# Multi-group cross-attention with query, key, value and output projections

A Trainium2 kernel in raw Bass, and a series of changes to it. Each change is traced through the code, then its result is given.

`project_context` runs 24 projection runs that turn the context into keys and values: the sync queue loads raw pieces, the scalar and vector queues split them into HI and LO float32r parts, and the tensor queue sums three products of parts per pair of pieces. Its k blocks and v tiles go through two-deep PSUM and SBUF buffers to DRAM. `attend` then processes 80 units (16 batches times 5 blocks of 4 heads) in a software pipeline of slots with 8 steps each; in one slot different units are at their query, score, log-sum-exp, value and output stages. Each token group has its own softmax, whose maximum and log-sum enter the transposed scores as extra rows of `qpack` and `kpack`. The engines run separate queues, and semaphore counts order all sharing of buffers between them.

## The inputs

The reference program's inputs, by name, type and shape:

~~~text
x: float32 [16, 512, 640]
ctx_2048: float32 [16, 512, 1024]
L0_xattn_to_q_w: float32 [640, 640]
L0_xattn_to_k_w: float32 [1024, 640]
L0_xattn_to_v_w: float32 [1024, 640]
L0_xattn_to_k_object_w: float32 [1024, 640]
L0_xattn_to_v_object_w: float32 [1024, 640]
L0_xattn_to_k_others_w: float32 [1024, 640]
L0_xattn_to_v_others_w: float32 [1024, 640]
L0_xattn_to_k_ip_w: float32 [1024, 640]
L0_xattn_to_v_ip_w: float32 [1024, 640]
L0_xattn_to_out_w: float32 [640, 640]
L0_xattn_to_out_b: float32 [640]
~~~

## The kernel

This version passes the check below.

~~~python
from contextlib import ExitStack
import concourse.bass as bass
from concourse import mybir
ALU = mybir.AluOpType
ACT = mybir.ActivationFunctionType
AX_X = mybir.AxisListType.X
F32 = mybir.dt.float32
F32R = mybir.dt.float32r
BF16 = mybir.dt.bfloat16
BATCH = 16
TOK = 512
CH = 640
CTX = 1024
HD = 32
P = 128
QC = CH // P
CC = CTX // P
HPU = P // HD
N_TXT, N_OBJ, N_OTH = 77, 4, 4
SMALL = N_TXT + N_OBJ + N_OTH
N_IP = TOK - SMALL
REST = P - SMALL
GROUPS = 4
SCALE = float(HD) ** -0.5
HI, LO = 0, 1
PASSES = ((HI, HI), (HI, LO), (LO, HI))
IPN = TOK - SMALL + 1
TXT_B = 4
REST_B = 8
N_TXT_RUNS = BATCH // TXT_B
N_REST_RUNS = BATCH // REST_B
RUN_OBJ = N_TXT_RUNS
RUN_OTH = RUN_OBJ + 1
RUN_REST = RUN_OTH + 1
RUN_IP = RUN_REST + N_REST_RUNS
RUNS = RUN_IP + BATCH
RAW = 4
WS = 3
def v_tiles(n):
    return [(a, min(P, n - a)) for a in range(0, n, P)]
def wait(eng, sem, value):
    if isinstance(value, int) and value <= 0:
        return
    eng.wait_ge(sem, value)
def project_context(nc, d):
    with ExitStack() as ctx:
        def sb(name, shape, dt):
            return ctx.enter_context(nc.sbuf_tensor(name, shape, dt))
        def sem(name):
            return ctx.enter_context(nc.semaphore(name))
        w = sb("w_split", [P, WS, 2, CC, CH], F32R)
        c = sb("ctx_split", [P, 2, 2, CC, IPN], F32R)
        raw = sb("raw", [P, RAW, CH], F32)
        k_out = sb("k_out", [P, 2, 2, TOK], F32R)
        v_out = sb("v_out", [P, 2, CH], F32)
        k_ps = ctx.enter_context(nc.psum_tensor("k_ps", [P, 2, 512], F32))
        v_ps = ctx.enter_context(nc.psum_tensor("v_ps", [P, 2, 2, 512], F32))
        raw_in = [sem(f"raw_in{r}") for r in range(RAW)]
        piece_hi = sem("piece_hi")
        piece_lo = sem("piece_lo")
        k_acc = sem("k_acc")
        k_hi = sem("k_hi")
        k_lo = sem("k_lo")
        v_acc = sem("v_acc")
        v_sb = sem("v_sb")
        k_stored = [sem(f"k_stored{r}") for r in range(2)]
        v_stored = [sem(f"v_stored{r}") for r in range(2)]
        W_ORDER = [("k_txt", 0, -1), ("v_txt", 1, -1), ("k_obj", 2, 0), ("v_obj", 0, RUN_OBJ - 1),
                   ("k_oth", 1, RUN_OBJ - 1), ("v_oth", 2, RUN_OBJ), ("k_ip", 0, RUN_OBJ), ("v_ip", 1, RUN_OTH)]
        SLOT = {name: slot for name, slot, _ in W_ORDER}
        def group_of(run):
            return ("txt" if run < RUN_OBJ else "obj" if run < RUN_OTH else "oth" if run < RUN_REST else
                    "rest" if run < RUN_IP else "ip")
        def width(run):
            return {"txt": TXT_B * N_TXT, "obj": BATCH * N_OBJ, "oth": BATCH * N_OTH, "rest": REST_B * REST,
                    "ip": IPN}[group_of(run)]
        def k_blocks(run):
            return 0 if group_of(run) == "rest" else QC
        def tiles(run):
            if group_of(run) == "ip":
                return [(P * (t + 1) - SMALL + 1, P) for t in range(TOK // P - 1)]
            return v_tiles(width(run))
        k_base, v_base, lots = [0], [0], []
        for run in range(RUNS):
            k_base.append(k_base[-1] + k_blocks(run))
            v_base.append(v_base[-1] + len(tiles(run)))
        lots += [("w", "k_txt"), ("c", 0), ("w", "v_txt")]
        for run in range(RUNS - 1):
            lots += [("c", run + 1)] + [("w", name) for name, _, after in W_ORDER if after == run]
        LOT = {lot: n for n, lot in enumerate(lots)}
        def pieces_upto(kind, which):
            return CC * (LOT[(kind, which)] + 1)
        def ready(run):
            need = [pieces_upto("c", run)]
            g = "ip" if group_of(run) == "rest" else group_of(run)
            need += [pieces_upto("w", f"v_{g}")] + [pieces_upto("w", f"k_{g}")] * (k_blocks(run) > 0)
            return max(need)
        PER_TURN = 2
        TURNS = (BATCH - PER_TURN) // PER_TURN
        D_PIECE, D_K, D_V = PER_TURN * CC, PER_TURN * QC, PER_TURN * len(tiles(RUN_IP))
        def ctx_src(run0, i, n):
            g, rows = group_of(run0), slice(n * P, (n + 1) * P)
            if g == "ip":
                return d["ctxT"][run0 - RUN_IP + PER_TURN * i, rows, TOK - IPN:TOK]
            if g == "txt":
                return d["ctxT_txt"][rows, run0 * width(0):(run0 + 1) * width(0)]
            if g == "rest":
                return d["ctxT_rest"][rows, (run0 - RUN_REST) * width(run0):(run0 - RUN_REST + 1) * width(run0)]
            return d[f"ctxT_{g}"][rows, :]
        def in_turns(eng, one_run):
            for run in range(RUN_IP):
                one_run(run, 0)
            with eng.Fori(0, TURNS) as i:
                for run in range(RUN_IP, RUN_IP + PER_TURN):
                    one_run(run, i)
            for run in range(RUNS - PER_TURN, RUNS):
                one_run(run, 0)
        block = ctx.enter_context(nc.Block())
        @block.sync
        def _(sp):
            def load(k0, i, src):
                wait(sp, piece_lo, k0 - RAW + 1 + D_PIECE * i)
                sp.dma_start(raw[:, k0 % RAW, 0:src.shape[-1]], src).then_inc(raw_in[k0 % RAW], 16)
            def load_w(name):
                for n in range(CC):
                    load(CC * LOT[("w", name)] + n, 0, d[name][n * P:(n + 1) * P, :])
            load_w("k_txt")
            for n in range(CC):
                load(CC * LOT[("c", 0)] + n, 0, ctx_src(0, 0, n))
            load_w("v_txt")
            def store_k(run0, i, m):
                k0, g, n = k_base[run0] + m, group_of(run0), width(run0)
                wait(sp, k_lo, k0 + 1 + D_K * i)
                for part in (HI, LO):
                    rows = slice(m * P, (m + 1) * P)
                    if g == "ip":
                        dst = d["kT"][run0 - RUN_IP + PER_TURN * i, part, rows, SMALL:TOK]
                        src = k_out[:, k0 % 2, part, 1:n]
                    else:
                        at, size = {"txt": (0, N_TXT), "obj": (N_TXT, N_OBJ), "oth": (N_TXT + N_OBJ, N_OTH)}[g]
                        b0 = TXT_B * run0 if g == "txt" else 0
                        dst = d["kT"][b0:b0 + n // size, part, rows, at:at + size].rearrange("b p t -> p b t")
                        src = k_out[:, k0 % 2, part, 0:n].rearrange("p (b t) -> p b t", t=size)
                    sp.dma_start(dst, src.bitcast(F32)).then_inc(k_stored[k0 % 2], 16)
            def store_v(run0, i, t):
                v0, g, (a, rows) = v_base[run0] + t, group_of(run0), tiles(run0)[t]
                if g == "ip":
                    dst = d["v_ip_rows"][run0 - RUN_IP + PER_TURN * i, t * P:(t + 1) * P, :]
                else:
                    a += {"txt": run0, "rest": run0 - RUN_REST}.get(g, 0) * width(run0)
                    dst = d[f"v_{g}_rows"][a:a + rows, :]
                wait(sp, v_sb, v0 + 1 + D_V * i)
                sp.dma_start(dst, v_out[0:rows, v0 % 2, :]).then_inc(v_stored[v0 % 2], 16)
            def one_run(run0, i):
                blocks = k_blocks(run0)
                for n in range(CC):
                    if run0 < RUNS - 1:
                        load(CC * LOT[("c", run0 + 1)] + n, i, ctx_src(run0 + 1, i, n))
                    if n < blocks:
                        store_k(run0, i, n)
                    elif n - blocks < len(tiles(run0)):
                        store_v(run0, i, n - blocks)
                for name, _, after in W_ORDER:
                    if after == run0:
                        load_w(name)
            in_turns(sp, one_run)
            for r in range(2):
                sp.wait_ge(k_stored[r], 32 * ((k_base[RUNS] - r + 1) // 2))
                sp.wait_ge(v_stored[r], 16 * ((v_base[RUNS] - r + 1) // 2))
        @block.scalar
        def _(act):
            def split_hi(k0, i, dst, n):
                wait(act, raw_in[k0 % RAW], 16 * (k0 // RAW + 1) + 16 * (D_PIECE // RAW) * i)
                nc.scalar.activation(dst, raw[:, k0 % RAW, 0:n], ACT.Copy).then_inc(piece_hi, 1)
            def split_ctx(run0, i, n):
                if n == 0:
                    wait(act, v_acc, v_base[max(run0 - 1, 0)] + D_V * i)
                split_hi(CC * LOT[("c", run0)] + n, i, c[:, run0 % 2, HI, n, 0:width(run0)], width(run0))
            def split_w(name, after):
                wait(act, v_acc, v_base[after + 1])
                for n in range(CC):
                    split_hi(CC * LOT[("w", name)] + n, 0, w[:, SLOT[name], HI, n, :], CH)
            split_w("k_txt", -1)
            for n in range(CC):
                split_ctx(0, 0, n)
            split_w("v_txt", -1)
            def keep_k(run0, i, m):
                k0, n = k_base[run0] + m, width(run0)
                wait(act, k_acc, k0 + 1 + D_K * i)
                wait(act, k_stored[k0 % 2], 32 * (k0 // 2) + 16 * D_K * i)
                nc.scalar.activation(k_out[:, k0 % 2, HI, 0:n], k_ps[:, k0 % 2, 0:n], ACT.Copy).then_inc(k_hi, 1)
            def keep_v(run0, i, t):
                v0, rows = v_base[run0] + t, tiles(run0)[t][1]
                wait(act, v_acc, v0 + 1 + D_V * i)
                wait(act, v_stored[v0 % 2], 16 * (v0 // 2) + 8 * D_V * i)
                nc.scalar.activation(v_out[0:rows, v0 % 2, :].rearrange("p (a n) -> p a n", a=2),
                                     v_ps[0:rows, v0 % 2, :, 0:CH // 2], ACT.Copy).then_inc(v_sb, 1)
            def one_run(run0, i):
                blocks = k_blocks(run0)
                for n in range(CC):
                    if run0 < RUNS - 1:
                        split_ctx(run0 + 1, i, n)
                    if n < blocks:
                        keep_k(run0, i, n)
                    elif n - blocks < len(tiles(run0)):
                        keep_v(run0, i, n - blocks)
                for name, _, after in W_ORDER:
                    if after == run0:
                        split_w(name, after)
            in_turns(act, one_run)
        @block.vector
        def _(dve):
            def split_lo(k0, i, hi, lo, n):
                wait(dve, piece_hi, k0 + 1 + D_PIECE * i)
                nc.vector.tensor_tensor(lo, raw[:, k0 % RAW, 0:n], hi.bitcast(F32), ALU.subtract).then_inc(piece_lo, 1)
            def split_ctx(run0, i, n):
                b, wd = run0 % 2, width(run0)
                split_lo(CC * LOT[("c", run0)] + n, i, c[:, b, HI, n, 0:wd], c[:, b, LO, n, 0:wd], wd)
            def split_w(name):
                s = SLOT[name]
                for n in range(CC):
                    split_lo(CC * LOT[("w", name)] + n, 0, w[:, s, HI, n, :], w[:, s, LO, n, :], CH)
            split_w("k_txt")
            for n in range(CC):
                split_ctx(0, 0, n)
            split_w("v_txt")
            def keep_k(run0, i, m):
                k0, n = k_base[run0] + m, width(run0)
                wait(dve, k_hi, k0 + 1 + D_K * i)
                nc.vector.tensor_tensor(k_out[:, k0 % 2, LO, 0:n], k_ps[:, k0 % 2, 0:n],
                                        k_out[:, k0 % 2, HI, 0:n].bitcast(F32), ALU.subtract).then_inc(k_lo, 1)
            def one_run(run0, i):
                for n in range(CC):
                    if run0 < RUNS - 1:
                        split_ctx(run0 + 1, i, n)
                    if n < k_blocks(run0):
                        keep_k(run0, i, n)
                for name, _, after in W_ORDER:
                    if after == run0:
                        split_w(name)
            in_turns(dve, one_run)
        @block.tensor
        def _(pe):
            def one_run(run0, i):
                g, n, b = group_of(run0), width(run0), run0 % 2
                wg = "ip" if g == "rest" else g
                wait(pe, piece_lo, ready(run0) + D_PIECE * i)
                for m in range(k_blocks(run0)):
                    k0, s = k_base[run0] + m, SLOT[f"k_{wg}"]
                    wait(pe, k_lo, k0 - 1 + D_K * i)
                    for q in range(CC):
                        for z, (pw, px) in enumerate(PASSES):
                            last = nc.tensor.matmul(k_ps[:, k0 % 2, 0:n], w[:, s, pw, q, m * P:(m + 1) * P],
                                                    c[:, b, px, q, 0:n], start=(q == 0 and z == 0),
                                                    stop=(q == CC - 1 and z == len(PASSES) - 1))
                    last.then_inc(k_acc, 1)
                s = SLOT[f"v_{wg}"]
                for t, (a, rows) in enumerate(tiles(run0)):
                    v0 = v_base[run0] + t
                    wait(pe, v_sb, v0 - 1 + D_V * i)
                    for half in range(2):
                        for q in range(CC):
                            for z, (px, pw) in enumerate(PASSES):
                                last = nc.tensor.matmul(
                                    v_ps[0:rows, v0 % 2, half, 0:CH // 2], c[:, b, px, q, a:a + rows],
                                    w[:, s, pw, q, half * (CH // 2):(half + 1) * (CH // 2)],
                                    start=(q == 0 and z == 0), stop=(q == CC - 1 and z == len(PASSES) - 1))
                    last.then_inc(v_acc, 1)
            in_turns(pe, one_run)
UNITS = BATCH * QC
RING = 3
LOOP = RING * QC
STEPS = 8
QT = TOK // P
KT = TOK // P
PAIRS = HPU * QT // 2
ITEMS = HPU * KT
PR = 8
XR = 3
ROWS_S = 3 * HD
ROWS_ST = ROWS_S + 2 * GROUPS
BLOCKS = ((HI, HI), (LO, HI), (HI, LO))
IP = GROUPS - 1
LAST_LAG = 5
def attend(nc, d):
    with ExitStack() as ctx:
        def sb(name, shape, dt):
            return ctx.enter_context(nc.sbuf_tensor(name, shape, dt))
        def psum(name, shape):
            return ctx.enter_context(nc.psum_tensor(name, shape, F32))
        def sem(name):
            return ctx.enter_context(nc.semaphore(name))
        wq = sb("wq", [P, 2, QC, CH], F32R)
        wo = sb("wo", [P, 2, QC, CH], F32R)
        xraw = sb("xraw", [P, XR, CH], F32)
        xs = sb("xs", [P, 2, QC, TOK], F32R)
        q_out = sb("q_out", [P, 2, TOK], F32R)
        qpack = sb("qpack", [P, RING, HPU, TOK], F32R)
        kpack = sb("kpack", [P, RING, HPU, TOK], F32R)
        group_rows = sb("group_rows", [P, TOK], F32)
        vt = sb("vt", [P, RING, KT, P], F32)
        small = sb("small", [P, HPU * QT, SMALL], F32)
        negmax = sb("negmax", [P, RING, QT, GROUPS, HPU], F32)
        sums = sb("sums", [P, RING, QT, GROUPS, HPU], F32)
        logs = sb("logs", [P, QT, GROUPS, HPU], F32)
        neglse = sb("neglse", [P, QT, GROUPS, HPU], F32)
        neglse2 = sb("neglse2", [P, QT, 2, GROUPS, HPU], F32R)
        lse_rows = sb("lse_rows", [2 * GROUPS * HPU, TOK], F32R)
        unused = sb("unused", [P, 2, 2, N_IP], BF16)
        probs = sb("probs", [P, PR, TOK], F32)
        heads = sb("heads", [P, RING, 2, TOK], F32R)
        acc = sb("acc", [P, QC, TOK], F32)
        ident = sb("ident", [P, P], F32)
        bias = sb("bias", [P, QC], F32)
        s_ps = psum("s_ps", [P, 2, 2, 512])
        st_ps = psum("st_ps", [P, 2, 512])
        o_ps = psum("o_ps", [P, 512])
        m_ps = psum("m_ps", [P, 512])
        const_in = sem("const_in")
        raw_in = [sem(f"raw2_in{r}") for r in range(XR)]
        x_hi, x_lo = sem("x_hi"), sem("x_lo")
        rows_set = sem("rows_set")
        q_acc, q_hi, q_lo = sem("q_acc"), sem("q_hi"), sem("q_lo")
        q_packed = [sem(f"q_packed{r}") for r in range(RING)]
        k_packed = [sem(f"k_packed{r}") for r in range(RING)]
        v_in = [sem(f"v_in{r}") for r in range(RING)]
        s_done = sem("s_done")
        s_max = sem("s_max")
        s_exp = sem("s_exp")
        row_max = sem("row_max")
        sm_sub = sem("sm_sub")
        sm_exp = sem("sm_exp")
        sm_sum = sem("sm_sum")
        ln_done = sem("ln_done")
        lse_step = sem("lse_step")
        lse_t = sem("lse_t")
        lse_sb = sem("lse_sb")
        lse_packed = [sem(f"lse_packed{r}") for r in range(RING)]
        st_done = sem("st_done")
        p_done = sem("p_done")
        pv_done = sem("pv_done")
        o_hi, o_lo = sem("o_hi"), sem("o_lo")
        y_done = sem("y_done")
        y_added = sem("y_added")
        res_in = [sem(f"res_in{c}") for c in range(QC)]
        y_out = [sem(f"y_out{c}") for c in range(QC)]
        def count(per, k, i, more=0):
            return per * k + more + per * LOOP * i
        def use(k, i):
            return k // RING + 1 + (LOOP // RING) * i
        def batch(k, i):
            return k // QC + (LOOP // QC) * i
        def there(k, i):
            return 0 <= k < UNITS if isinstance(i, int) else True
        PRELUDE = LAST_LAG
        TURNS = (UNITS - PRELUDE) // LOOP
        assert PRELUDE + TURNS * LOOP == UNITS
        def in_slots(eng, slot):
            for m in range(PRELUDE):
                slot(m, 0)
            with eng.Fori(0, TURNS) as i:
                for m in range(PRELUDE, PRELUDE + LOOP):
                    slot(m, i)
            for m in range(UNITS, UNITS + LAST_LAG):
                slot(m, 0)
        def pair_at(m, k):
            return (m - 1, k - 6) if k >= 6 else (m - 2, k + 2)
        def items_at(m, k):
            u, at = (m - 3, k - 3) if k >= 3 else (m - 4, k + 5)
            return u, (2 * at, 2 * at + 1)
        PIECES_W = 2 * QC
        def piece(k, i, c):
            return PIECES_W + k + c
        block = ctx.enter_context(nc.Block())
        @block.sync
        def _(sp):
            sp.dma_start(ident[:, :], d["ident"]).then_inc(const_in, 16)
            sp.dma_start(bias[:, :], d["bias"]).then_inc(const_in, 16)
            sp.dma_start(group_rows[ROWS_S:ROWS_ST, :], d["group_rows"]).then_inc(const_in, 16)
            def load(n, i, src):
                wait(sp, x_lo, n - XR + 1 + LOOP * i)
                sp.dma_start(xraw[:, n % XR, 0:src.shape[-1]], src).then_inc(raw_in[n % XR], 16)
            for c in range(QC):
                sp.dma_start(acc[:, c, :], d["xT"][0, c * P:(c + 1) * P, :]).then_inc(res_in[c], 16)
            for z, name in enumerate(("wq", "wo")):
                for c in range(QC):
                    load(z * QC + c, 0, d[name][c * P:(c + 1) * P, :])
            def pack(u, i):
                r, b, cols = u % RING, batch(u, i), slice(u % QC * P, (u % QC + 1) * P)
                wait(sp, st_done, count(ITEMS, u - RING + 1, i))
                for n, (_, part) in enumerate(BLOCKS):
                    sp.dma_start(kpack[n * HD:(n + 1) * HD, r, :, :].bitcast(F32),
                                 d["kT"][b, part, cols, :].rearrange("(j c) t -> c j t", c=HD)).then_inc(k_packed[r], 16)
                wait(sp, q_lo, count(1, u, i, 1))
                for n, (part, _) in enumerate(BLOCKS):
                    for j in range(HPU):
                        sp.dma_start(qpack[n * HD:(n + 1) * HD, r, j, :].bitcast(F32),
                                     q_out[j * HD:(j + 1) * HD, part, :].bitcast(F32)).then_inc(q_packed[r], 16)
                wait(sp, pv_done, count(KT, u - RING + 1, i))
                row = 0
                for g, n in (("txt", N_TXT), ("obj", N_OBJ), ("oth", N_OTH), ("rest", REST)):
                    sp.dma_start(vt[row:row + n, r, 0, :], d[f"v_{g}_rows"][bass.ds(b * n, n), cols]).then_inc(v_in[r], 16)
                    row += n
                sp.dma_start(vt[:, r, 1:KT, :], d["v_ip_rows"][b, :, cols].rearrange("(t p) n -> p t n", p=P))\
                    .then_inc(v_in[r], 16)
            def slot(m, i):
                if m % QC == 0 and there(m, i):
                    for c in range(QC):
                        load(piece(m, i, c), i, d["xT"][batch(m, i), c * P:(c + 1) * P, :])
                u = m - 3
                if there(u, i):
                    wait(sp, lse_sb, count(1, u, i, 1))
                    sp.dma_start(qpack[ROWS_S:ROWS_ST, u % RING, :, :].bitcast(F32), lse_rows[:, :].bitcast(F32)).then_inc(lse_packed[u % RING], 16)
                if there(m - 1, i):
                    pack(m - 1, i)
                u = m - 5
                if there(u, i) and u % QC == QC - 1:
                    b = batch(u, i)
                    for c in range(QC):
                        wait(sp, y_added, count(QC, u, i, c + 1))
                        sp.dma_start(d["yT"][b, c * P:(c + 1) * P, :], acc[:, c, :]).then_inc(y_out[c], 16)
                    if m < UNITS + LAST_LAG - 1:
                        for c in range(QC):
                            wait(sp, y_out[c], 16 * (b + 1))
                            sp.dma_start(acc[:, c, :], d["xT"][b + 1, c * P:(c + 1) * P, :]).then_inc(res_in[c], 16)
            in_slots(sp, slot)
            for c in range(QC):
                sp.wait_ge(y_out[c], 16 * BATCH)
        @block.gpsimd
        def _(pool):
            pool.wait_ge(const_in, 48)
            for r in range(RING):
                for j in range(HPU):
                    nc.gpsimd.tensor_copy(kpack[ROWS_S:ROWS_ST, r, j, :], group_rows[ROWS_S:ROWS_ST, :]).then_inc(rows_set, 1)
        @block.tensor
        def _(pe):
            pe.wait_ge(const_in, 48)
            pe.wait_ge(rows_set, RING * HPU)
            def scores(u, p, i):
                j, t0, n = p // 2, 2 * (p % 2), PAIRS * u + p
                if p == 0:
                    wait(pe, q_packed[u % RING], 16 * len(BLOCKS) * HPU * use(u, i))
                    wait(pe, k_packed[u % RING], 16 * len(BLOCKS) * use(u, i))
                wait(pe, s_exp, count(PAIRS, u, i, p - 1))
                for z in range(2):
                    t = t0 + z
                    last = nc.tensor.matmul(s_ps[:, n % 2, z, :], qpack[0:ROWS_S, u % RING, j, t * P:(t + 1) * P],
                                            kpack[0:ROWS_S, u % RING, j, :], start=True, stop=True)
                last.then_inc(s_done, 1)
            def scores_t(u, items, i):
                r = u % RING
                if items[0] == 0:
                    wait(pe, lse_packed[r], 16 * use(u, i))
                for x in items:
                    kt, j = x // HPU, x % HPU
                    wait(pe, p_done, count(ITEMS, u, i, x - 1))
                    nc.tensor.matmul(st_ps[:, x % 2, :], kpack[0:ROWS_ST, r, j, kt * P:(kt + 1) * P],
                                     qpack[0:ROWS_ST, r, j, :], start=True, stop=True).then_inc(st_done, 1)
            def values(u, kt, i):
                r = u % RING
                if kt == 0:
                    wait(pe, v_in[r], 16 * 5 * use(u, i))
                    wait(pe, o_lo, count(1, u, i))
                wait(pe, p_done, count(ITEMS, u, i, HPU * (kt + 1)))
                for j in range(HPU):
                    last = nc.tensor.matmul(o_ps[j * HD:(j + 1) * HD, :], vt[:, r, kt, j * HD:(j + 1) * HD],
                                            probs[:, (HPU * kt + j) % PR, :], start=(kt == 0), stop=(kt == KT - 1))
                last.then_inc(pv_done, 1)
            def queries(u, i, products):
                if products[0] == 0:
                    wait(pe, y_added, count(QC, u - 4, i))
                    wait(pe, x_lo, piece(u // QC * QC, i, QC) + LOOP * i)
                cols = slice(u % QC * P, (u % QC + 1) * P)
                for n in products:
                    c, (pw, px) = n // len(PASSES), PASSES[n % len(PASSES)]
                    last = nc.tensor.matmul(m_ps[:, :], wq[:, pw, c, cols], xs[:, px, c, :], start=(n == 0),
                                            stop=(n == QC * len(PASSES) - 1))
                if products[-1] == QC * len(PASSES) - 1:
                    last.then_inc(q_acc, 1)
            def transpose_lse(u, i):
                wait(pe, q_lo, count(1, u, i, 3) if there(u + 2, i) else UNITS)
                wait(pe, lse_step, count(3, u, i, 3))
                for t in range(QT):
                    last = nc.tensor.transpose(m_ps[0:2 * GROUPS * HPU, t * P:(t + 1) * P],
                                               neglse2[:, t, :, :, :].bitcast(F32).rearrange("p a g j -> p (a g j)"),
                                               ident[:, :])
                last.then_inc(lse_t, 1)
            def output(u, i, c):
                if c == 0:
                    wait(pe, o_lo, count(1, u, i, 1))
                    wait(pe, lse_sb, count(1, u, i, 3) if there(u + 2, i) else UNITS)
                wait(pe, y_added, count(QC, u, i, c))
                for n, (pw, po) in enumerate(PASSES):
                    last = nc.tensor.matmul(m_ps[:, :], wo[:, pw, u % QC, c * P:(c + 1) * P], heads[:, u % RING, po, :],
                                            start=(n == 0), stop=(n == len(PASSES) - 1))
                last.then_inc(y_done, 1)
            def slot(m, i):
                for k in range(STEPS):
                    if k in (2, 3, 4) and there(m - 5, i):
                        output(m - 5, i, 2 * (k - 2))
                    u, p = pair_at(m, k)
                    if there(u, i):
                        scores(u, p, i)
                    u, items = items_at(m, k)
                    if there(u, i):
                        scores_t(u, items, i)
                    if k == 6 and there(m, i):
                        queries(m, i, range(0, 8))
                    if k == 7 and there(m, i):
                        queries(m, i, range(8, QC * len(PASSES)))
                    if k == 1 and there(m - 3, i):
                        transpose_lse(m - 3, i)
                    if k in (2, 3) and there(m - 5, i):
                        output(m - 5, i, 2 * (k - 2) + 1)
                    for at, lag, kt in ((5, 3, 0), (7, 3, 1), (1, 4, 2), (3, 4, 3)):
                        if k == at and there(m - lag, i):
                            values(m - lag, kt, i)
            in_slots(pe, slot)
        @block.scalar
        def _(act):
            def split_hi(n, i, dst, width):
                wait(act, raw_in[n % XR], 16 * (n // XR + 1) + 16 * (LOOP // XR) * i)
                nc.scalar.activation(dst, xraw[:, n % XR, 0:width], ACT.Copy).then_inc(x_hi, 1)
            for z, w in enumerate((wq, wo)):
                for c in range(QC):
                    split_hi(z * QC + c, 0, w[:, HI, c, :], CH)
            def prob(u, items, i):
                for x in items:
                    wait(act, st_done, count(ITEMS, u, i, x + 1))
                    if x % HPU == 0:
                        wait(act, pv_done, count(KT, u, i, x // HPU - 1))
                    nc.scalar.activation(probs[:, x % PR, :], st_ps[:, x % 2, :], ACT.Exp).then_inc(p_done, 1)
            def ip_sums(u, p, i):
                j, t0, n, r = p // 2, 2 * (p % 2), PAIRS * u + p, u % RING
                wait(act, s_max, count(2 * PAIRS, u, i, 2 * (p + 1)))
                for z in range(2):
                    t = t0 + z
                    last = nc.scalar.activation(unused[:, n % 2, z, :], s_ps[:, n % 2, z, SMALL:TOK], ACT.Exp,
                                                bias=negmax[:, r, t, IP, j:j + 1],
                                                accum_out=sums[:, r, t, IP, j:j + 1])
                last.then_inc(s_exp, 1)
            def small_exp(u, h, i):
                wait(act, sm_sub, count(4, u, i, 2 * (h + 1)))
                half = small[:, h * 8:(h + 1) * 8, :]
                nc.scalar.activation(half, half, ACT.Exp).then_inc(sm_exp, 1)
            def logs_of(u, i):
                wait(act, sm_sum, count(4, u, i, 4))
                wait(act, s_exp, count(PAIRS, u, i, PAIRS))
                wait(act, lse_step, count(3, u, i))
                nc.scalar.activation(logs[:, :, :, :], sums[:, u % RING, :, :, :], ACT.Ln).then_inc(ln_done, 1)
            def slot(m, i):
                for k in range(STEPS):
                    if k == 0 and there(m - 3, i):
                        logs_of(m - 3, i)
                    if k == 0 and there(m - 1, i):
                        u = m - 1
                        wait(act, q_acc, count(1, u, i, 1))
                        if not isinstance(i, int) or u > 0:
                            wait(act, q_packed[(u - 1) % RING], 16 * len(BLOCKS) * HPU * use(u - 1, i))
                        nc.scalar.activation(q_out[:, HI, :], m_ps[:, :], ACT.Copy, scale=SCALE).then_inc(q_hi, 1)
                    u, items = items_at(m, k)
                    if there(u, i):
                        prob(u, items, i)
                    u, p = pair_at(m, k)
                    if there(u, i):
                        ip_sums(u, p, i)
                    if k in (3, 7) and there(m - 2, i):
                        small_exp(m - 2, k // 4, i)
                    if k == 4 and there(m - 4, i):
                        u = m - 4
                        wait(act, pv_done, count(KT, u, i, KT))
                        wait(act, y_done, count(QC, u - 1, i, 1))
                        nc.scalar.activation(heads[:, u % RING, HI, :], o_ps[:, :], ACT.Copy).then_inc(o_hi, 1)
                    if m % QC == 0 and k < QC and there(m, i):
                        if k == 0:
                            wait(act, q_acc, count(1, m, i))
                        split_hi(piece(m, i, k), i, xs[:, HI, k, :], TOK)
            in_slots(act, slot)
        @block.vector
        def _(dve):
            def split_lo(n, i, hi, lo, width):
                wait(dve, x_hi, n + 1 + LOOP * i)
                nc.vector.tensor_tensor(lo, xraw[:, n % XR, 0:width], hi.bitcast(F32), ALU.subtract).then_inc(x_lo, 1)
            for z, w in enumerate((wq, wo)):
                for c in range(QC):
                    split_lo(z * QC + c, 0, w[:, HI, c, :], w[:, LO, c, :], CH)
            def pair_max(u, p, i):
                j, t0, n, r = p // 2, 2 * (p % 2), PAIRS * u + p, u % RING
                wait(dve, s_done, count(PAIRS, u, i, p + 1))
                nc.vector.tensor_reduce(negmax[:, r, t0:t0 + 2, IP, j], s_ps[:, n % 2, :, SMALL:TOK], AX_X, ALU.max,
                                        negate=True).then_inc(s_max, 1)
                if p % (PAIRS // 2) == 0:
                    wait(dve, sm_sum, count(4, u - 1, i, 2 + 2 * (p // (PAIRS // 2))))
                w = j * QT + t0
                nc.vector.tensor_copy(small[:, w:w + 2, :], s_ps[:, n % 2, :, 0:SMALL]).then_inc(s_max, 1)
            def halves(h):
                s = small[:, h * 8:(h + 1) * 8, :]
                return (s[:, :, 0:N_TXT].rearrange("p (j t) n -> p j t n", t=QT),
                        s[:, :, N_TXT:SMALL].rearrange("p (j t) (g n) -> p j t g n", t=QT, g=2))
            def stat(tile, r, h):
                s = tile[:, r, :, :, 2 * h:2 * h + 2]
                return (s[:, :, 0, :].rearrange("p t j -> p j t"), s[:, :, 1:3, :].rearrange("p t g j -> p j t g"))
            def less_max(u, h, i):
                (txt, two), (m_txt, m_two) = halves(h), stat(negmax, u % RING, h)
                wait(dve, s_max, count(2 * PAIRS, u, i, PAIRS * (h + 1)))
                nc.vector.tensor_reduce(m_txt, txt, AX_X, ALU.max, negate=True).then_inc(row_max, 1)
                for j in range(2):
                    last = nc.vector.tensor_reduce(m_two[:, j], two[:, j], AX_X, ALU.max, negate=True)
                last.then_inc(row_max, 1)
                wait(dve, row_max, count(4, u, i, 2 * (h + 1)))
                nc.vector.tensor_tensor(txt, txt, m_txt.unsqueeze(3).to_broadcast([P, 2, QT, N_TXT]), ALU.add)\
                    .then_inc(sm_sub, 1)
                for j in range(2):
                    last = nc.vector.tensor_tensor(two[:, j], two[:, j],
                                                   m_two[:, j].unsqueeze(3).to_broadcast([P, QT, 2, N_OBJ]), ALU.add)
                last.then_inc(sm_sub, 1)
            def small_sums(u, h, i):
                (txt, two), (s_txt, s_two) = halves(h), stat(sums, u % RING, h)
                wait(dve, sm_exp, count(2, u, i, h + 1))
                nc.vector.tensor_reduce(s_txt, txt, AX_X, ALU.add).then_inc(sm_sum, 1)
                for j in range(2):
                    last = nc.vector.tensor_reduce(s_two[:, j], two[:, j], AX_X, ALU.add)
                last.then_inc(sm_sum, 1)
            def lse_parts(u, i):
                wait(dve, lse_t, count(1, u, i))
                wait(dve, ln_done, count(1, u, i, 1))
                nc.vector.tensor_tensor(neglse[:, :, :, :], negmax[:, u % RING, :, :, :], logs[:, :, :, :],
                                        ALU.subtract).then_inc(lse_step, 1)
                wait(dve, lse_step, count(3, u, i, 1))
                nc.vector.tensor_copy(neglse2[:, :, HI, :, :], neglse[:, :, :, :]).then_inc(lse_step, 1)
                wait(dve, lse_step, count(3, u, i, 2))
                nc.vector.tensor_tensor(neglse2[:, :, LO, :, :], neglse[:, :, :, :],
                                        neglse2[:, :, HI, :, :].bitcast(F32), ALU.subtract).then_inc(lse_step, 1)
            def lse_keep(u, i):
                wait(dve, lse_t, count(1, u, i, 1))
                if not isinstance(i, int) or u > 0:
                    wait(dve, lse_packed[(u - 1) % RING], 16 * use(u - 1, i))
                nc.vector.tensor_copy(lse_rows[:, :], m_ps[0:2 * GROUPS * HPU, :]).then_inc(lse_sb, 1)
            def add_output(u, i, c):
                wait(dve, y_done, count(QC, u, i, c + 1))
                if u % QC == 0:
                    wait(dve, res_in[c], 16 * (batch(u, i) + 1))
                    dve.wait_ge(const_in, 48)
                    nc.vector.scalar_tensor_tensor(out=acc[:, c, :], in0=m_ps[:, :], scalar=bias[:, c:c + 1],
                                                   in1=acc[:, c, :], op0=ALU.add, op1=ALU.add).then_inc(y_added, 1)
                else:
                    wait(dve, y_added, count(QC, u - 1, i, c + 1))
                    nc.vector.tensor_tensor(acc[:, c, :], m_ps[:, :], acc[:, c, :], ALU.add).then_inc(y_added, 1)
            def slot(m, i):
                for k in range(STEPS):
                    if k == 0 and there(m - 1, i):
                        wait(dve, q_hi, count(1, m - 1, i, 1))
                        nc.vector.scalar_tensor_tensor(out=q_out[:, LO, :], in0=m_ps[:, :], scalar=SCALE,
                                                       in1=q_out[:, HI, :].bitcast(F32), op0=ALU.mult,
                                                       op1=ALU.subtract).then_inc(q_lo, 1)
                    if k == 0 and there(m - 3, i):
                        lse_parts(m - 3, i)
                    if k in (3, 4) and there(m - 5, i):
                        add_output(m - 5, i, 2 * k - 5)
                    u, p = pair_at(m, k)
                    if there(u, i):
                        pair_max(u, p, i)
                    if k == 1 and there(m - 3, i):
                        lse_keep(m - 3, i)
                    if k in (2, 3, 4) and there(m - 5, i):
                        add_output(m - 5, i, 2 * (k - 2))
                    if k in (2, 6) and there(m - 2, i):
                        less_max(m - 2, k // 4, i)
                    if k in (4, 7) and there(m - 2, i):
                        small_sums(m - 2, k // 6, i)
                    if k == 4 and there(m - 4, i):
                        u = m - 4
                        wait(dve, o_hi, count(1, u, i, 1))
                        nc.vector.tensor_tensor(heads[:, u % RING, LO, :], o_ps[:, :],
                                                heads[:, u % RING, HI, :].bitcast(F32), ALU.subtract).then_inc(o_lo, 1)
                    if m % QC == 0 and k < QC and there(m, i):
                        split_lo(piece(m, i, k), i, xs[:, HI, k, :], xs[:, LO, k, :], TOK)
            in_slots(dve, slot)
WEIGHTS = {"k_txt": "to_k_w", "v_txt": "to_v_w", "k_obj": "to_k_object_w", "v_obj": "to_v_object_w",
           "k_oth": "to_k_others_w", "v_oth": "to_v_others_w", "k_ip": "to_k_ip_w", "v_ip": "to_v_ip_w",
           "wq": "to_q_w", "wo": "to_out_w"}
def build(nc, d):
    project_context(nc, d)
    attend(nc, d)
def kernel(**inputs):
    import numpy as _np
    import concourse.bacc as _bacc
    from concourse import mybir as _mybir
    from concourse.bass_utils import run_bass_kernel_spmd as _run
    x, context = _np.asarray(inputs["x"]), _np.asarray(inputs["ctx_2048"])
    host = {"xT": x.transpose(0, 2, 1), "ctxT": context.transpose(0, 2, 1)}
    by_channel = context.transpose(2, 0, 1)
    at = 0
    for g, n in (("txt", N_TXT), ("obj", N_OBJ), ("oth", N_OTH), ("rest", REST)):
        host[f"ctxT_{g}"] = by_channel[:, :, at:at + n].reshape(CTX, BATCH * n)
        at += n
    for name, source in WEIGHTS.items():
        host[name] = _np.asarray(inputs[f"L0_xattn_{source}"])
    host["bias"] = _np.asarray(inputs["L0_xattn_to_out_b"]).reshape(QC, P).T
    bounds = [0, N_TXT, N_TXT + N_OBJ, SMALL, TOK]
    rows = _np.zeros((2 * GROUPS, TOK), _np.float32)
    for g in range(GROUPS):
        rows[[g, GROUPS + g], bounds[g]:bounds[g + 1]] = 1
    host["group_rows"] = rows
    host["ident"] = _np.eye(P, dtype=_np.float32)
    nc = _bacc.Bacc("TRN2", target_bir_lowering=False, num_devices=1)
    arrays, d = {}, {}
    for name, a in host.items():
        arrays[f"in_{name}"] = _np.ascontiguousarray(a)
        d[name] = nc.dram_tensor(f"in_{name}", a.shape, F32, kind="ExternalInput").ap()
    d["kT"] = nc.dram_tensor("kT", (BATCH, 2, CH, TOK), F32, kind="Internal").ap()
    for g, n in (("txt", N_TXT), ("obj", N_OBJ), ("oth", N_OTH), ("rest", REST)):
        d[f"v_{g}_rows"] = nc.dram_tensor(f"v_{g}_rows", (BATCH * n, CH), F32, kind="Internal").ap()
    d["v_ip_rows"] = nc.dram_tensor("v_ip_rows", (BATCH, TOK - P, CH), F32, kind="Internal").ap()
    d["yT"] = nc.dram_tensor("out_yT", (BATCH, CH, TOK), F32, kind="ExternalOutput").ap()
    build(nc, d)
    r = _run(nc, [arrays], core_ids=[0])
    return _np.ascontiguousarray(r.results[0]["out_yT"].transpose(0, 2, 1))
~~~

## The check

Each version is built for the chip and then run in the instruction-level simulator with its race detector on. The run must end, and the outputs must be finite and agree with the reference within bounds. A version can fail by a data race (a PSUM bank conflict among them), a semaphore race, a deadlock, NaN or inf, wrong values, a read of memory that it has not written, or a refusal by the build. The simulator fills memory that was never written with NaN and refuses most reads of bytes that still belong to an earlier tile.

## Change 1, to the kernel above

~~~diff
--- before.py
+++ after.py
@@ -152,14 +152,12 @@
                 wait(sp, v_sb, v0 + 1 + D_V * i)
                 sp.dma_start(dst, v_out[0:rows, v0 % 2, :]).then_inc(v_stored[v0 % 2], 16)
             def one_run(run0, i):
-                blocks = k_blocks(run0)
+                steps = [(store_k, m) for m in range(k_blocks(run0))] + [(store_v, t) for t in range(len(tiles(run0)))]
                 for n in range(CC):
                     if run0 < RUNS - 1:
                         load(CC * LOT[("c", run0 + 1)] + n, i, ctx_src(run0 + 1, i, n))
-                    if n < blocks:
-                        store_k(run0, i, n)
-                    elif n - blocks < len(tiles(run0)):
-                        store_v(run0, i, n - blocks)
+                    if n < len(steps):
+                        steps[n][0](run0, i, steps[n][1])
                 for name, _, after in W_ORDER:
                     if after == run0:
                         load_w(name)
@@ -196,14 +194,12 @@
                 nc.scalar.activation(v_out[0:rows, v0 % 2, :].rearrange("p (a n) -> p a n", a=2),
                                      v_ps[0:rows, v0 % 2, :, 0:CH // 2], ACT.Copy).then_inc(v_sb, 1)
             def one_run(run0, i):
-                blocks = k_blocks(run0)
+                steps = [(keep_k, m) for m in range(k_blocks(run0))] + [(keep_v, t) for t in range(len(tiles(run0)))]
                 for n in range(CC):
                     if run0 < RUNS - 1:
                         split_ctx(run0 + 1, i, n)
-                    if n < blocks:
-                        keep_k(run0, i, n)
-                    elif n - blocks < len(tiles(run0)):
-                        keep_v(run0, i, n - blocks)
+                    if n < len(steps):
+                        steps[n][0](run0, i, steps[n][1])
                 for name, _, after in W_ORDER:
                     if after == run0:
                         split_w(name, after)
@@ -410,6 +406,7 @@
                 u = m - 3
                 if there(u, i):
                     wait(sp, lse_sb, count(1, u, i, 1))
+                    wait(sp, st_done, count(ITEMS, u - 1, i, 1))
                     sp.dma_start(qpack[ROWS_S:ROWS_ST, u % RING, :, :].bitcast(F32), lse_rows[:, :].bitcast(F32)).then_inc(lse_packed[u % RING], 16)
                 if there(m - 1, i):
                     pack(m - 1, i)
~~~

The sync and scalar queues of `project_context` take their store and keep calls from a `steps` list, and the sync queue gains a wait on `st_done` before the `lse_rows` DMA into `qpack`. Two things are to be checked: whether `st_done` can reach `count(ITEMS, u - 1, i, 1)` without anything the sync queue issues later, and whether the first `CC` entries of `steps` cover every k block and v tile.

In slot `m` the sync queue has `u = m - 3`, so the added value is `16 * (m - 4) + 1`: the first `scores_t` item of unit `m - 4`. `items_at` puts that matmul in slot `m - 1`, step 3. It needs `lse_packed` of unit `m - 4`, a DMA that the sync queue issued in its own slot `m - 1`. The wait just above, on `lse_sb`, is met by `lse_keep(m - 3)`, which needs `transpose_lse(m - 3)` in slot `m`, step 1. "TensorE: Matmul & The Clock Gate" in the Trainium skill says that matmuls complete in program order, so `st_done` has its value once `lse_sb` passes. For `u = 0` the value is -15 and `wait` returns.

`CC` is 8. `steps` has 5 blocks and 3 tiles for a txt or ip run, 5 and 1 for obj and oth, 0 and 3 for rest. The longest list has exactly 8 entries. Entry `n` is block `n` below `blocks` and tile `n - blocks` from there on, the same call at the same `n` on both queues, so nothing is dropped or moved.

Verdict: it passes the check.

Result: the version passed the check.

## Change 2, on top of change 1

~~~diff
--- before.py
+++ after.py
@@ -277,6 +277,7 @@
 ROWS_ST = ROWS_S + 2 * GROUPS
 BLOCKS = ((HI, HI), (LO, HI), (HI, LO))
 IP = GROUPS - 1
+Y_STEPS = range(2, 2 + QC)
 LAST_LAG = 5
 def attend(nc, d):
     with ExitStack() as ctx:
@@ -406,7 +407,6 @@
                 u = m - 3
                 if there(u, i):
                     wait(sp, lse_sb, count(1, u, i, 1))
-                    wait(sp, st_done, count(ITEMS, u - 1, i, 1))
                     sp.dma_start(qpack[ROWS_S:ROWS_ST, u % RING, :, :].bitcast(F32), lse_rows[:, :].bitcast(F32)).then_inc(lse_packed[u % RING], 16)
                 if there(m - 1, i):
                     pack(m - 1, i)
~~~

The change removes the sync queue's wait on `st_done` before the `lse_rows` DMA into `qpack`, and defines a constant `Y_STEPS`. Two things are to be checked: whether the wait on `lse_sb` alone orders that DMA after the `scores_t` matmuls that read the same `qpack` slot `RING` units earlier, and whether `lse_keep` rewrites `lse_rows` only after the preceding DMA has read it.

The DMA for unit `u` is issued in slot `u + 3` and writes rows 96 to 103 of `qpack` slot `u % 3`. The earlier readers of those rows are the 16 `scores_t` items of unit `u - 3`, the last two in slot `u + 1`, step 2. `lse_sb` reaches `u + 1` through `lse_keep(u)`, which waits for `lse_t` from `transpose_lse(u)` in slot `u + 3`, step 1, behind those items on a queue whose matmuls complete in order. The sync queue also passed `pack(u)` in slot `u + 1`, which waits for `st_done` at `16 * (u - 2)`, the whole of unit `u - 3`. The DMA is ordered after every reader.

`lse_rows` is a single buffer. `lse_keep(u)` waits for `lse_packed[(u - 1) % RING]` at `16 * use(u - 1, i)`. Each unit adds 16 to the semaphore of its slot, so unit 4 needs 32 on slot 0, from units 0 and 3. The full count means that the DMA has landed, and so has read its source. Unit 0 has no predecessor and skips the wait. The definition of `Y_STEPS` emits no instruction.

Verdict: it passes the check.

Result: the version passed the check.

## Change 3, on top of change 2

~~~diff
--- before.py
+++ after.py
@@ -277,7 +277,6 @@
 ROWS_ST = ROWS_S + 2 * GROUPS
 BLOCKS = ((HI, HI), (LO, HI), (HI, LO))
 IP = GROUPS - 1
-Y_STEPS = range(2, 2 + QC)
 LAST_LAG = 5
 def attend(nc, d):
     with ExitStack() as ctx:
@@ -303,7 +302,7 @@
         neglse = sb("neglse", [P, QT, GROUPS, HPU], F32)
         neglse2 = sb("neglse2", [P, QT, 2, GROUPS, HPU], F32R)
         lse_rows = sb("lse_rows", [2 * GROUPS * HPU, TOK], F32R)
-        unused = sb("unused", [P, 2, 2, N_IP], BF16)
+        unused = sb("unused", [P, 2, N_IP], BF16)
         probs = sb("probs", [P, PR, TOK], F32)
         heads = sb("heads", [P, RING, 2, TOK], F32R)
         acc = sb("acc", [P, QC, TOK], F32)
@@ -532,7 +531,7 @@
                 wait(act, s_max, count(2 * PAIRS, u, i, 2 * (p + 1)))
                 for z in range(2):
                     t = t0 + z
-                    last = nc.scalar.activation(unused[:, n % 2, z, :], s_ps[:, n % 2, z, SMALL:TOK], ACT.Exp,
+                    last = nc.scalar.activation(unused[:, z, :], s_ps[:, n % 2, z, SMALL:TOK], ACT.Exp,
                                                 bias=negmax[:, r, t, IP, j:j + 1],
                                                 accum_out=sums[:, r, t, IP, j:j + 1])
                 last.then_inc(s_exp, 1)
@@ -586,8 +585,6 @@
                 wait(dve, s_done, count(PAIRS, u, i, p + 1))
                 nc.vector.tensor_reduce(negmax[:, r, t0:t0 + 2, IP, j], s_ps[:, n % 2, :, SMALL:TOK], AX_X, ALU.max,
                                         negate=True).then_inc(s_max, 1)
-                if p % (PAIRS // 2) == 0:
-                    wait(dve, sm_sum, count(4, u - 1, i, 2 + 2 * (p // (PAIRS // 2))))
                 w = j * QT + t0
                 nc.vector.tensor_copy(small[:, w:w + 2, :], s_ps[:, n % 2, :, 0:SMALL]).then_inc(s_max, 1)
             def halves(h):
~~~

The change removes the pair dimension from `unused`, drops the `sm_sum` wait before the copy into `small` in `pair_max`, and deletes the constant `Y_STEPS`. Two things are to be checked: whether scalar-queue order alone suffices for successive `ip_sums` calls writing the same `unused` bytes, and whether vector-queue order alone keeps `pair_max` from overwriting a half of `small` before `small_sums` of the preceding unit has read it.

`ip_sums` now writes `unused[:, z, :]` for `z` 0 and 1 whatever the pair, so pairs 0 and 1 of unit 0 write the same bytes. Pair 1 waits for `s_max` at 4, made by `pair_max` after `s_done` at 2. Behind that, `scores(0, 1)` waits for `s_exp` at 0, which is no wait. For pair `p` the chain through `s_exp` reaches back only to pair `p - 2`, the distance at which `n % 2` had reused the bytes. No wait of the scalar queue covers the earlier write, and queue order alone does not order the two writes for the detector. They race. `unused` is a discarded output, since the sums leave through `accum_out`; nothing reads it, so the missing order breaks the detector's rule without changing a result.

The removed `sm_sum` wait had values -2 and 0 in unit 0 and held nothing there. In unit 1 only vector-queue order stands between `small_sums(0, 0)` at step 4 of slot 2 and the copy of pair 0 at step 6. `scores(1, 0)` needs `s_exp` at 7, so the writes of pairs 0 and 1 to `unused` come first.

Verdict: it fails with a data race.

Result: the version failed with a data race.

~~~text
RaceCondition: Single-core race (core 0)
WRITE(unused) without proper synchronization with prior op WRITE(unused) which is Activation instruction #451, but this WRITE is only synchronized with Activation instructions through #450.
Prior Instruction I-9746 : ACT Activation wait:S[s_max]>=2 out=[dt.bfloat16@unused_set:[[854, 128], [1, 427]], dt.float32@sums_set+12:[[192, 128], [1, 1]]] in=[dt.float32@s_ps_set+85:[[2048, 128], [1, 427]], dt.float32@negmax_set+12:[[192, 128], [1, 1]], 1, 0] func=ActivationFunctionType.Exp 
Current Instruction I-9749 : ACT Activation wait:S[s_max]>=4 out=[dt.bfloat16@unused_set:[[854, 128], [1, 427]], dt.float32@sums_set+44:[[192, 128], [1, 1]]] in=[dt.float32@s_ps_set+1109:[[2048, 128], [1, 427]], dt.float32@negmax_set+44:[[192, 128], [1, 1]], 1, 0] func=ActivationFunctionType.Exp 
~~~
